# A change to a kernel

A Trainium2 kernel in raw Bass. Each change is traced through the code before it is run; then its result is given, and at the end why.

## The inputs

From the reference program:

~~~python
kernel_name = 'mk_adaln_d1_jaxref_r4_bd0e4c'
~~~

The reference program's inputs, by name, type and shape:

~~~text
L0_attn_hidden_states: float32 [4, 1024, 256]
L0_attn_Wq: float32 [256, 256]
L0_attn_Wk: float32 [256, 256]
L0_attn_Wv: float32 [256, 256]
L0_attn_Wg: float32 [256, 256]
L0_attn_Wo: float32 [256, 256]
L0_attn_lepe_w: float32 [256, 1, 5]
L0_attn_lepe_b: float32 [256]
L0_ffn_router_weight: float32 [32, 256]
L0_ffn_e_score_bias: float32 [32]
L0_ffn_gate_up_proj: float32 [32, 256, 256]
L0_ffn_down_proj: float32 [32, 256, 128]
L0_ffn_shared_gate_w: float32 [256, 256]
L0_ffn_shared_up_w: float32 [256, 256]
L0_ffn_shared_down_w: float32 [256, 256]
L0_c: float32 [4, 256]
L0_wmod: float32 [256, 1536]
~~~

## The kernel

This version passes the check below. Parts that the changes do not touch are left out, as marked.

~~~python
from contextlib import ExitStack
import numpy as np
import concourse.bass as bass
from concourse import mybir
F32 = mybir.dt.float32
I32 = mybir.dt.int32
U32 = mybir.dt.uint32
ALU = mybir.AluOpType
ACT = mybir.ActivationFunctionType
AX_X = mybir.AxisListType.X
PE, DVE, ACTE, SP = mybir.EngineType.PE, mybir.EngineType.DVE, mybir.EngineType.Activation, mybir.EngineType.SP
P = 128
B, S, D = 4, 1024, 256
H, DK = 8, 32
HW = DK // 2
C = D // P
# ... lines 17 to 19 left out
HALF = 512
HALVES = S // HALF
TPH = HALF // P
PAIRS = TILES // 2
T = B * S
# ... lines 25 to 27 left out
E, I, TOPK = 32, 128, 6
WCOLS = C * 2 * I + D
DOWN = C * 2 * I
# ... lines 31 to 36 left out
ROW = D + 2 * E
REGION = T + P
BLOCKS = T * TOPK // P + E
OUT_ROWS = TOPK * T
BUF = 8
# ... lines 42 to 45 left out
BY_DVE = [[k for k in range(TOPK) if k not in by_pe] for by_pe in BY_PE]
# ... lines 47 to 52 stand in the diff
BEFORE = 5
LAST, AMONG = [BEFORE], [BEFORE + 1, BEFORE + 2]
TAIL = [0, 1, 2, LAST[0], 3, 4] + AMONG
UNIT = PART // 2
UNITS = [(i, n) for i in AMONG for n in range(PART // UNIT)]
assert sorted(TAIL) == list(range(PARTS))
CLEAR = FIN - 1
FULL = (T - S) * TOPK // P - E
assert FULL == BLOCKS // 2 and FULL % UNROLL == 0
FIRST_UNIT = FULL // UNROLL - len(UNITS)
UNIT_LOADS = FIRST_UNIT * LAPS
def adaln_block_kernel(nc, x, w_q, w_k, w_v, w_g, w_o, lepe_w, lepe_b, w_router, e_bias, w_experts,
                       w_sg, w_su, w_sd, c_t, w_mod, rope_dim, consts, rank_consts, out):
    ctx = ExitStack()
    with ctx:
        def sb(name, shape, dt=F32):
            return ctx.enter_context(nc.sbuf_tensor(name, shape, dt))
        def psum(name, shape):
            return ctx.enter_context(nc.psum_tensor(name, shape, F32))
        def sem(name):
            return ctx.enter_context(nc.semaphore(name))
        rows = nc.dram_tensor("expert_rows", ((E + 1) * REGION, ROW), F32, kind="Internal").ap()
        h2_cols = nc.dram_tensor("h2_cols", (PARTS - 2, P, C, HALF), F32, kind="Internal").ap()
        outs = nc.dram_tensor("expert_outs", (OUT_ROWS, D), F32, kind="Internal").ap()
        ps_narrow = psum("ps_narrow", [P, 2, 512])
        ps_wide = psum("ps_wide", [P, 2, 2, 512])
        ps_kv = psum("ps_kv", [P, C, 512])
# ... lines 80 to 82 left out
        ident = cst[:, 0:P]
# ... lines 84 to 88 left out
        before = rcst[:, 0:P]
        ones = rcst[:, P:2 * P]
        base1 = rcst[:, 2 * P:2 * P + E]
        tok0 = rcst[:, 2 * P + E:2 * P + E + TILES]
        block_no = rcst[0:E, 2 * P + E + TILES:2 * P + E + TILES + FULL]
        ended = rcst[0:E, 2 * P + E + TILES + FULL:2 * P + E + TILES + 2 * FULL]
        pad_no = rcst[:, 2 * P + E + TILES + BLOCKS:2 * P + E + TILES + BLOCKS + 1]
        pad_row = sb("pad_row", [P, ROW])
        seen = sb("seen", [P, TILES + 1, E])
        ecol = sb("ecol", [E, 8])
        ecol_i = sb("ecol_i", [E, 4], I32)
        table = sb("table", [1, 2, BLOCKS], I32)
        pad_f = sb("pad_f", [1, E])
# ... lines 102 to 108 stand in the diff
            n = int(np.prod(shape))
            o = at[0] if overlay is None else overlay
            if overlay is None:
                at[0] += n
            assert o + n <= ARENA, (o, n)
            v = arena[0:rows_, o:o + n]
            if len(shape) == 2:
                v = v.rearrange("p (a b) -> p a b", a=shape[0])
            if len(shape) == 3:
                v = v.rearrange("p (a b c) -> p a b c", a=shape[0], b=shape[1])
            return v
        wall = take(E, WCOLS)
        wall_end = at[0]
        at[0] = 0
        fin = [[take(PART, D) for _ in range(TOPK)] for _ in range(FIN)]
        assert at[0] <= wall_end and CLEAR * PART * TOPK * D <= (E - 1) * WCOLS
        at[0] = 0
# ... lines 126 to 157 left out
        at[0] = max(at[0], wall_end)
# ... lines 159 to 162 left out
        yb_first = take(BUF, D, overlay=h2t_at)
# ... lines 164 to 166 left out
        wgu = take(4, DOWN, overlay=h2_at)
# ... lines 168 to 172 left out
        routing_at = at[0]
# ... lines 174 to 180 left out
        psm = take(TILES)
# ... lines 182 to 185 left out
        comb = take(TILES, E)
        counted_at = at[0]
        mask, planes, not_first = (take(TILES, E) for _ in range(3))
        slot8 = take(TILES, 8)
        tok = take(TILES)
        tab_of = [take(3, FULL, overlay=left_at, rows_=1), take(3, FULL, overlay=counted_at, rows_=1)]
# ... lines 192 to 201 stand in the diff
        ring_at = at[0]
        xb = take(BUF, ROW)
        hrow_even = take(TILES, ROW, overlay=ring_at)
        assert BUF == TILES
        at[0] = max(at[0], ring_at + 2 * C * HALF)
        hrows = [hrow_even, hrow_odd]
        LATE_AT = h1_at - C * HALF
# ... lines 209 to 223 stand in the diff
        shared_cols = [[i[:, c, :] for c in range(C)] if i is not None else in_two for i in shared_in]
        mid = ([late[0], late[2]] + [take(C, HALF, overlay=h2_at + i * C * HALF) for i in range(2)]
               + [tail_in[1], take(C, HALF, overlay=h2_at)])
        rope_rows = take(2, TILES, HW, overlay=rope_at)
        moments = take(TPH, 6, overlay=rope_at + 2 * TILES * HW)
        mean_var = take(TPH, 2, overlay=rope_at + 2 * TILES * HW + TPH * 6)
# ... lines 230 to 236 stand in the diff
        s_stored = sem("s_padding_block_and_h2_stored")
# ... lines 238 to 246 left out
        s_pad_row = sem("s_pad_row")
# ... lines 248 to 274 left out
        s_mask, s_rank, s_taken, s_slot = sem("s_chosen"), sem("s_ranked"), sem("s_ranks_taken"), sem("s_slots")
# ... lines 276 to 282 stand in the diff
        s_table = sem("s_table")
        s_xb = [sem(f"s_block_in{i}") for i in range(BUF)]
# ... lines 285 to 290 stand in the diff
        s_fin = [sem(f"s_outputs_in{i}") for i in range(PARTS)]
        s_fin_pe = [sem(f"s_outputs_in_for_tensor{i}") for i in range(PARTS)]
        s_acc, s_read, s_res = sem("s_planes_summed"), sem("s_planes_read"), sem("s_result")
        summed = [ps_narrow, ps_kv]
# ... lines 295 to 309 left out
        def out_banks(hf):
# ... lines 311 to 319 stand in the diff
                sp.dma_start(x2[:, hf * TPH:(hf + 1) * TPH, :], x_v[0][:, hf * TPH:(hf + 1) * TPH, :]).then_inc(s_x_first[hf], 16)
# ... lines 321 to 329 left out
            sp.wait_ge(s_pad_row, 1)
            sp.dma_start(rows[E * REGION:E * REGION + P, :], pad_row[:]).then_inc(s_stored, 16)
            def keep_h2(b):
                sp.wait_ge(s_h2t, (b + 1) * PAIRS)
                for hf in range(HALVES):
                    sp.dma_start(h2_cols[b * HALVES + hf], h2t[:, :, hf * HALF:(hf + 1) * HALF]).then_inc(s_stored, 16)
# ... lines 336 to 352 left out
            for e in range(EARLY):
                sp.dma_start(wall[:, e], w_experts[:, e]).then_inc(s_wall, 16)
            sp.wait_ge(s_x2, B * HALVES)
            for e in range(EARLY, E - LATE):
                sp.dma_start(wall[:, e], w_experts[:, e]).then_inc(s_wall, 16)
            sp.wait_ge(s_sd, 2)
            for e in range(E - LATE, E):
                sp.dma_start(wall[:, e], w_experts[:, e]).then_inc(s_wall, 16)
            def write_padding(e):
                first = nc.values_load(pad_at[0:1, e:e + 1], engines=(SP,), min_val=0, max_val=E * REGION - P,
                                       skip_runtime_bounds_check_because="an expert has no more rows than there are tokens")
                sp.dma_start(rows[bass.ds(first, P), :], pad_row[:]).then_inc(s_pad, 16)
            def first_row_of(j):
                return nc.values_load(table[0:1, 1, bass.ds(j, 1)], engines=(SP,), min_val=0, max_val=E * REGION,
                                      skip_runtime_bounds_check_because="rows are kept within the padding block when the table is made")
            def load_blocks(g, first_round):
# ... lines 369 to 376 stand in the diff
            first_padded = HALFWAY - -(-E // PADS)
            sp.wait_ge(s_table, 1)
# ... lines 379 to 381 left out
            for g in range(1, HALFWAY):
                load_blocks(g, False)
                if g == UNIT_LOADS:
                    sp.wait_ge(s_table, 3)
# ... lines 386 to 388 left out
                if 0 <= at_expert < E:
                    if at_expert == 0:
                        sp.wait_ge(s_table, 2)
                    for e in range(at_expert, min(at_expert + PADS, E)):
                        write_padding(e)
            sp.wait_ge(s_table, 3)
# ... lines 395 to 398 left out
            def load_ahead(u):
                sp.dma_start(xb_end[:, u, :], rows[bass.ds(first_row_of(BLOCKS - BUF + u), P), :]).then_inc(s_xb_end[u], 16)
# ... lines 401 to 403 left out
            for g in range(HALFWAY + 1, HALFWAY + 1 + BUF):
                load_blocks(g, False)
                load_ahead(g - HALFWAY - 1)
                if g == HALFWAY + 1:
                    sp.wait_ge(s_ud, len(UNITS))
# ... lines 409 to 412 left out
            def load_planes(n):
                if n >= FIN:
                    sp.wait_ge(s_res, n - FIN + 1)
                first = ORDER[TAIL[n]] * PART * P
# ... lines 417 to 419 left out
            for u in range(UNROLL):
                sp.wait_ge(s_put[u], written[u])
            for n in range(CLEAR):
# ... lines 423 to 429 stand in the diff
        def _(pool):
            last_row = nc.gpsimd.to_reg(E * REGION - 1)
            last_out = nc.gpsimd.to_reg(OUT_ROWS - 1)
# ... lines 433 to 437 left out
            def scatter_rows(b, first, end):
                for n in range(first, end):
                    scatter_row(b, n)
# ... lines 441 to 519 left out
            pool.wait_ge(s_sd, BEFORE - 1)
            scatter_rows(B - 1, 3, 6)
            pool.wait_ge(s_su, BEFORE)
            scatter_rows(B - 1, 6, 9)
# ... lines 524 to 539 stand in the diff
                    scatter_row(B - 1, n)
        @block.scalar
        def _(act):
# ... lines 543 to 546 left out
            def shared_silu(i):
                act.wait_ge(s_sg, i + 1)
                nc.scalar.activation(mid[i], ps_wide[:, 0], ACT.Silu).then_inc(s_sgs, 1)
# ... lines 550 to 729 left out
                    copy_h1(b + 1, 3)
# ... lines 731 to 772 stand in the diff
                act.dma_start(out_v[:, tiles, :], x2[:, tiles, :]).then_inc(s_out, 16)
# ... lines 774 to 778 left out
        def _(pe):
            mm = nc.tensor.matmul
# ... lines 781 to 799 left out
            def second_columns():
                for m in range(2 * C):
                    for c in range(C):
                        first = 3 * D + m * P
# ... lines 804 to 825 left out
            def shared_down(i):
                pe.wait_ge(s_sm, i + 1)
                if i:
                    pe.wait_ge(s_sx, i)
# ... lines 830 to 836 left out
            def shared_down_onto(i, into):
                pe.wait_ge(s_sm, i + 1)
                for t in range(PART):
                    for c in range(C):
                        last = mm(into[:, t // 2, (t % 2) * D:(t % 2 + 1) * D], mid[i][:, c, t * P:(t + 1) * P],
                                  wsd[:, c, :], start=False, stop=(t % 2 == 1 and c == C - 1))
# ... lines 843 to 866 stand in the diff
                def turn(src, ready, done, first, p):
                    pe.wait_ge(ready, first + p + 1)
# ... lines 869 to 872 left out
                    last.then_inc(done, 1)
# ... lines 874 to 887 left out
                def turn_rows(p):
# ... lines 889 to 894 left out
                    for i in range(2):
                        tok = slice((2 * p + i) * P, (2 * p + i + 1) * P)
# ... lines 897 to 900 left out
                def project_rows(w, lhs, hf, slot, done):
                    for i in range(TPH):
                        for c in range(C):
                            first = (hf * TPH + i) * P
# ... lines 905 to 957 left out
                if front:
# ... lines 959 to 1010 left out
                    else:
                        project(wg, h1t, 1, 1, s_gp)
# ... lines 1013 to 1021 stand in the diff
                    pe.wait_ge(s_taken, b)
                    pe.wait_ge(s_table, 1)
# ... lines 1024 to 1044 left out
                if front:
# ... lines 1046 to 1072 left out
                    nc.tensor.transpose(ps_wide[:, 0, 1, 0:P], rden, ident).then_inc(s_rdt, 1)
# ... lines 1074 to 1093 left out
                    pe.wait_ge(s_o, b * HALVES + 2)
# ... lines 1095 to 1124 stand in the diff
                if n:
# ... lines 1126 to 1137 stand in the diff
                    for c in range(C):
# ... lines 1139 to 1156 stand in the diff
            shared_gate(4)
# ... lines 1158 to 1180 stand in the diff
                shares = TAIL[n] in LAST
# ... lines 1182 to 1188 left out
                last.then_inc(s_acc, 1)
# ... lines 1190 to 1198 stand in the diff
                sum_planes(n)
        @block.vector
        def _(dve):
            v = nc.vector
            linked = [0]
            def link(ins):
                ins.then_inc(s_link, 1)
                linked[0] += 1
                dve.wait_ge(s_link, linked[0])
# ... lines 1208 to 1275 left out
            def body(b, front, back, follows):
# ... lines 1277 to 1341 left out
                def take_ranks():
                    dve.wait_ge(s_rank, b)
                    v.tensor_tensor(comb, ps_narrow[:, 1, 0:TILES * E].rearrange("p (t e) -> p t e", e=E),
                                    base1[:, None, :].to_broadcast(wide), ALU.add).then_inc(s_taken, 1)
                    dve.wait_ge(s_taken, b + 1)
                    link(v.tensor_tensor(comb, comb, mask, ALU.mult))
                def slots():
# ... lines 1349 to 1355 left out
                    v.tensor_scalar(slot_i[:, :, 0:TOPK], slot8[:, :, 0:TOPK], -1.0, None, ALU.add)
                    link(v.tensor_tensor(comb, prob, mask, ALU.mult))
                    link(v.tensor_reduce(psm, comb, AX_X, ALU.add))
                def rows_of_slots():
# ... lines 1360 to 1369 stand in the diff
                    for j in taps:
                        for c in range(C):
                            last = v.scalar_tensor_tensor(lepe[:, c], vt[:, c, j:j + S], lw[:, c, j:j + 1], lepe[:, c],
                                                          ALU.mult, ALU.add)
# ... lines 1374 to 1388 left out
                def spread_rden():
                    dve.wait_ge(s_rdt, b + 1)
                    v.tensor_tensor(rden_x, ps_wide[0:TILES * H, 0, 1:2, 0:P].to_broadcast([TILES * H, TILES, P]),
                                    tile_mask[:, :, None].to_broadcast([TILES * H, TILES, P]), ALU.mult).then_inc(s_rdx, 1)
                def close_o(hf):
# ... lines 1394 to 1400 left out
                    v.tensor_tensor(num[:, hf], num[:, hf], gt[:, :, hf * HALF:(hf + 1) * HALF], ALU.mult).then_inc(s_o, 1)
                def gate_projection():
                    v.tensor_tensor(wo_g, wo, mod_row[:, b:b + 1, 0, :].to_broadcast([P, C, D]), ALU.mult).then_inc(s_wg, 1)
                def sum_v():
                    dve.wait_ge(s_tap, b + 1)
                    v.tensor_tensor(vsum, vsum_h[:, :, 0], vsum_h[:, :, 1], ALU.add).then_inc(s_vsum, 1)
                wide = [P, TILES, E]
                first = b == 0
                hurry, tabled = front and back, front and back and not follows
                if first:
                    rotate(0, 0, 1)
# ... lines 1412 to 1419 stand in the diff
                    dve.wait_ge(s_qk, 2)
# ... lines 1421 to 1433 left out
                elif hurry:
# ... lines 1435 to 1452 left out
                    spread_rden()
# ... lines 1454 to 1460 stand in the diff
                    softmax()
# ... lines 1462 to 1468 left out
                if front:
                    close_o(0)
                    close_o(1)
                    if hurry:
# ... lines 1473 to 1490 stand in the diff
                    v.tensor_tensor(ecol[:, 4:5], ecol[:, 3:4], ecol[:, 2:3], ALU.subtract).then_inc(s_nb, 1)
                else:
                    v.tensor_copy(ecol[:, 0:1], ei[:, 1:2]).then_inc(s_nb, 1)
# ... lines 1494 to 1509 stand in the diff
                    v.tensor_scalar(ecol[:, 6:7], ecol[:, 2:3], -1.0, None, ALU.mult)
# ... lines 1511 to 1537 stand in the diff
                by_tile = ps_kv[:, 0].rearrange("p (t d) -> p t d", d=D)
                first_tile = ORDER[i] * PART + at * UNIT
# ... lines 1540 to 1581 stand in the diff
                for k in BY_DVE[n][1:]:
                    link(v.tensor_tensor(f[0], f[0], f[k], ALU.add))
            def close(n):
# ... lines 1585 to 1587 left out
                v.tensor_tensor(f[0], f[0], summed[n % 2][:].rearrange("p a (t d) -> p (a t) d", d=D), ALU.add).then_inc(s_read, 1)
                dve.wait_ge(s_read, n + 1)
                link(v.tensor_tensor(f[0], f[0], gate_of(ORDER[TAIL[n]]), ALU.mult))
                v.tensor_tensor(part, part, f[0], ALU.add).then_inc(s_res, 1)
# ... lines 1592 to 1652 left out
~~~

## The check

Each version is built for the chip and then run in the instruction-level simulator with its race detector on. The run must end, and the outputs must be finite and agree with the reference within bounds. A version can fail by a data race, a semaphore race, a deadlock, NaN or inf, wrong values, a read of memory that it has not written, or a refusal by the build. The simulator fills memory that was never written with NaN and refuses most reads of bytes that still belong to an earlier tile. The race detector takes semaphore waits and drains, with what follows from them, as order. Queue order serves between TensorE's matmuls and transposes, except in the row-tile case below; on another engine it does not order a compute instruction's write after an earlier compute instruction's read, whatever the distance. It also counts as data races, when nothing orders them, two engines on one PSUM bank and 32-partition quadrant, reads included; two matmuls from different row tiles of one tiling mode into one bank and quadrant; and two Pool instructions in which different Q7 cores both read or both write the same 16 partitions, the cores being counted from each operand's start partition. A wait on an engine's compute instruction covers its earlier compute instructions. Most reads of SBUF or PSUM bytes last written under another tensor's name are refused, padding included.

## Change 1, to the kernel above

~~~diff
--- before.py
+++ after.py
@@ -47,6 +47,12 @@
 EVERY = 3
 LAPS = 2
 UNROLL = LAPS * BUF
+DUO = 2
+DUOS = BLOCKS // DUO
+DUOS_OF = UNROLL // DUO
+AT_ONCE = 8
+OUTS = UNROLL - 2
+METAS = UNROLL + BUF
 PART = TPH
 PARTS = NT // PART
 ORDER = [0, 1, PARTS - 2, PARTS - 1] + list(range(2, PARTS - 2))
@@ -102,7 +108,7 @@
         pad_at = sb("pad_at", [1, E], I32)
         put_f = sb("put_f", [1, UNROLL])
         put_at = sb("put_at", [1, 2, UNROLL], I32)
-        ARENA = 40576
+        ARENA = 40544
         arena = sb("arena", [P, ARENA])
         at = [0]
         def take(*shape, overlay=None, rows_=P):
@@ -192,10 +198,10 @@
         started = take(FULL, overlay=counted_at + 3 * FULL, rows_=E)
         assert left_at + 3 * FULL <= left_at + TILES * (E + 2) + TILES * 8
         routing_end, at[0] = at[0], routing_at
-        xbt = take(2, C * P)
-        hsil = take(2, P)
-        hmid = take(2, P)
-        at[0] = max(at[0], routing_end, routing_at + 4 * C * P + C * HALF + C * UNIT * P)
+        xbt = take(2, DUO * C * P)
+        hid = take(2, DUO * P)
+        blocks_end = at[0]
+        at[0] = max(at[0], routing_end, blocks_end + C * HALF)
         wsg = take(C, D)
         wsu = take(C, D)
         wsd = take(C, D)
@@ -209,15 +215,14 @@
         LATE = E - LATE_AT // WCOLS
         late = [take(C, HALF, overlay=LATE_AT + i * C * HALF) for i in range(3)]
         xb_end = take(BUF, ROW, overlay=hrow_at)
-        in_ranks = take(C, HALF, overlay=routing_at + 4 * C * P)
-        assert routing_at + 4 * C * P + C * HALF <= routing_end
+        in_ranks = take(C, HALF, overlay=blocks_end)
         tail_at = at[0]
         tail_in = [take(C, HALF) for _ in range(2)]
-        yb_second = take(BUF, D, overlay=tail_at)
-        yb = [(yb_second if u // BUF else yb_first)[:, u % BUF, :] for u in range(UNROLL)]
+        yb_second = take(OUTS - BUF, D, overlay=tail_at)
+        yb = [(yb_second if u // BUF else yb_first)[:, u % BUF, :] for u in range(OUTS)]
         rope_at = at[0]
         in_rope = take(HALF)
-        unit_mid = take(C, UNIT * P, overlay=routing_at + 4 * C * P + C * HALF)
+        unit_mid = take(C, UNIT * P, overlay=tail_at + (OUTS - BUF) * D)
         in_two = [rcst[:, 0:HALF], in_rope]
         shared_in = ([late[2], late[1]] + [h2t[:, :, hf * HALF:(hf + 1) * HALF] for hf in range(HALVES)]
                      + [tail_in[0], in_ranks, in_ranks, None])
@@ -230,7 +235,8 @@
         slots_i = [sb(f"slot_i{n}", [P, TILES, TOPK], U32) for n in range(2)]
         spare_v, spare_a = sb("spare_v", [P, 1]), sb("spare_a", [P, 4])
         s_spare = sem("s_spare_zeroed")
-        dest = sb("dest", [P, UNROLL], U32)
+        meta = sb("meta", [P, METAS, 2])
+        meta_i = meta[:].bitcast(U32)
         s_w_mod, s_w_proj, s_w = sem("s_modulation_in"), sem("s_projections_in"), sem("s_weights_in")
         s_x_first, s_x_rest = [sem(f"s_x_first_in{hf}") for hf in range(HALVES)], sem("s_x_rest_in")
         s_w_gates, s_xhat_v = sem("s_gates_in"), sem("s_xhat_by_vector")
@@ -276,7 +282,7 @@
         s_sg, s_sgs = sem("s_shared_gate"), sem("s_shared_silu")
         s_su, s_sm = sem("s_shared_up"), sem("s_shared_mid")
         s_sd, s_sx = sem("s_shared_down"), sem("s_shared_added")
-        s_ug, s_us = sem("s_unit_gate_up"), sem("s_unit_silu")
+        s_ug, s_us, s_uu = sem("s_unit_gate"), sem("s_unit_silu"), sem("s_unit_up")
         s_um, s_ud, s_ux = sem("s_unit_mid"), sem("s_unit_down"), sem("s_unit_added")
         s_cnt, s_nb, s_end, s_cmp, s_find = (sem("s_counted"), sem("s_blocks_of"), sem("s_ends"), sem("s_compared"),
                                              sem("s_found"))
@@ -285,6 +291,7 @@
         s_xb_end = [sem(f"s_last_block_in{i}") for i in range(BUF)]
         s_xbt, s_xbc = sem("s_block_transposed"), sem("s_block_copied")
         s_gu, s_hs, s_hm = sem("s_gate_up"), sem("s_silu"), sem("s_mid")
+        s_meta = sem("s_weights_and_rows_kept")
         s_wgu = sem("s_block_weights_copied")
         s_y, s_yc = sem("s_down"), sem("s_down_weighted")
         s_put = [sem(f"s_outputs_put{i}") for i in range(UNROLL)]
@@ -311,9 +318,15 @@
             return ps_kv[:] if hf else ps_wide[:, 0]
         def row_bank(p):
             return ps_narrow[:, 1 if p in (0, 3) else 0]
-        def expert_of(engine, j):
-            return nc.values_load(table[0:1, 0, bass.ds(j, 1)], engines=(engine,), min_val=0, max_val=E - 1,
-                                  skip_runtime_bounds_check_because="the table's experts are kept under E when it is made")
+        def experts_from(engine, j):
+            return nc.values_load_multi_w_load_instructions(
+                table[0:1, 0, j:j + AT_ONCE], engines=(engine,), min_val=0, max_val=E - 1,
+                skip_runtime_bounds_check_because="the table's experts are kept under E when it is made")[1]
+        def unit_at(p):
+            n = p // DUOS_OF - FIRST_UNIT
+            return n if 0 <= n < len(UNITS) else None
+        def gate_up_bank(p):
+            return ps_kv[:, 1] if p % 3 == 2 else ps_wide[:, 0, p % 3]
         @block.sync
         def _(sp):
             for hf in range(HALVES):
@@ -369,8 +382,8 @@
                 for u in range(BUF):
                     j = g * BUF + u
                     at_row = first_row_of(j)
-                    if not first_round:
-                        sp.wait_ge(s_yc, j - BUF + 1)
+                    if not first_round and u % DUO == 0:
+                        sp.wait_ge(s_meta, (j - BUF) // DUO + 1)
                     sp.dma_start(xb[:, u, :], rows[bass.ds(at_row, P), :]).then_inc(s_xb[u], 16)
             HALFWAY = FULL // BUF
             PADS = 3
@@ -423,7 +436,7 @@
                 load_planes(n)
             for u in range(UNROLL):
                 sp.wait_ge(s_put[u], 16 * ROUNDS // LAPS)
-            sp.wait_ge(s_y, BLOCKS)
+            sp.wait_ge(s_y, DUOS)
             for n in range(CLEAR, PARTS):
                 load_planes(n)
         @block.gpsimd
@@ -524,16 +537,14 @@
             pool.wait_ge(s_sd, BEFORE)
             scatter_rows(B - 1, 9, 11)
             pool.wait_ge(s_gu, 1)
-            scatter_rows(B - 1, 11, 12)
+            scatter_rows(B - 1, 11, 14)
             pool.wait_ge(s_gu, 2)
-            scatter_rows(B - 1, 12, 14)
-            pool.wait_ge(s_gu, 4)
             scatter_rows(B - 1, 14, AHEAD)
             for j in range(BLOCKS):
                 u = j % UNROLL
                 pool.wait_ge(s_yc, j + 1)
-                nc.gpsimd.indirect_dma_start(outs, bass.IndirectOffsetOnAxis(ap=dest[:, u:u + 1], axis=0),
-                                             yb[u], None, bounds_check=last_out,
+                nc.gpsimd.indirect_dma_start(outs, bass.IndirectOffsetOnAxis(ap=meta_i[:, j % METAS, 1:2], axis=0),
+                                             yb[j % OUTS], None, bounds_check=last_out,
                                              oob_is_err=False).then_inc(s_put[u], 16)
                 n = AHEAD + j // EVERY
                 if j % EVERY == EVERY - 1 and n < TILES * TOPK:
@@ -731,42 +742,40 @@
             rounds(act, body)
             for i in range(2, BEFORE):
                 shared_silu(i)
-            def copy_block(j, u):
-                act.wait_ge(s_xbt, j + 1)
-                nc.scalar.copy(xbt[:, u % 2, :], ps_narrow[:, u % 2, 0:C * P]).then_inc(s_xbc, 1)
-            def silu(j, u):
-                act.wait_ge(s_gu, j + 1)
-                nc.scalar.activation(hsil[:, u % 2, :], ps_wide[:, 0, u % 2, 0:P], ACT.Silu).then_inc(s_hs, 1)
-            def copy_weights(j, u):
-                e = expert_of(ACTE, j)
-                return nc.scalar.copy(wgu[:, u % 4:u % 4 + 1, :], wall[:, bass.ds(e, 1), 0:DOWN])
+            def copy_rows_of(p):
+                act.wait_ge(s_xbt, p + 1)
+                nc.scalar.copy(xbt[:, p % 2, :], ps_narrow[:, p % 2]).then_inc(s_xbc, 1)
+            def silu(p):
+                if p < 2:
+                    act.wait_ge(s_gu, p + 1)
+                else:
+                    act.wait_ge(s_y, p - 1)
+                nc.scalar.activation(hid[:, p % 2, :], gate_up_bank(p)[:, 0:DUO * P], ACT.Silu).then_inc(s_hs, 1)
+            expert = {}
+            def copy_weights(p):
+                for j in range(p * DUO, (p + 1) * DUO):
+                    if j % AT_ONCE == 0:
+                        expert.update(zip(range(j, j + AT_ONCE), experts_from(ACTE, j)))
+                    last = nc.scalar.copy(wgu[:, j % 4:j % 4 + 1, :], wall[:, bass.ds(expert[j], 1), 0:DOWN])
+                return last
             def unit_silu(n):
                 act.wait_ge(s_ug, n + 1)
                 nc.scalar.activation(unit_mid, ps_kv[:, 0].rearrange("p (c n) -> p c n", c=C), ACT.Silu).then_inc(s_us, 1)
-            def steps(g, last, with_unit=False):
-                for u in range(UNROLL):
-                    j = g * UNROLL + u
-                    if not (last and u == UNROLL - 1):
-                        copy_block(j + 1, u + 1)
-                    if not (last and u >= UNROLL - 3):
-                        copy_weights(j + 3, u + 3)
-                    silu(j, u)
-                    if u == 7 and with_unit:
-                        unit_silu(g - FIRST_UNIT)
-            G = BLOCKS // UNROLL
             act.wait_ge(s_slot, B + 1)
-            copy_block(0, 0)
             act.wait_ge(s_wall, 16 * E)
             act.wait_ge(s_sd, 4)
-            copy_weights(0, 0).then_inc(s_wgu, 1)
-            copy_weights(1, 1)
-            copy_weights(2, 2)
-            steps(0, False)
-            for g in range(1, G // 2):
-                steps(g, False, g >= FIRST_UNIT)
-            for g in range(G // 2, G - 1):
-                steps(g, False)
-            steps(G - 1, True)
+            copy_weights(0).then_inc(s_wgu, 1)
+            copy_rows_of(0)
+            copy_weights(1)
+            copy_rows_of(1)
+            for p in range(DUOS):
+                if p + 2 < DUOS:
+                    act.wait_ge(s_xbt, p + 3)
+                    copy_weights(p + 2)
+                    copy_rows_of(p + 2)
+                silu(p)
+                if unit_at(p) is not None and p % DUOS_OF == 1:
+                    unit_silu(unit_at(p))
             def put_out(n):
                 act.wait_ge(s_res, n + 1)
                 tiles = slice(ORDER[TAIL[n]] * PART, (ORDER[TAIL[n]] + 1) * PART)
@@ -843,24 +852,24 @@
                 return last
             def count(late_half, ps):
                 pe.wait_ge(s_slot, B + late_half)
-                last = mm(ps[0:E, 1, 0:1], seen[:, 0, :], ones[:, 0:1], start=True, stop=True)
+                last = mm(ps[0:E, 0:1], seen[:, 0, :], ones[:, 0:1], start=True, stop=True)
                 if late_half:
-                    last = mm(ps[0:1, 1, E:2 * E], ones[:, 0:1], seen[:, 0, :], start=True, stop=True)
+                    last = mm(ps[0:1, E:2 * E], ones[:, 0:1], seen[:, 0, :], start=True, stop=True)
                 last.then_inc(s_cnt, 1)
             def starts(late_half, ps):
                 pe.wait_ge(s_nb, late_half + 1)
-                last = mm(ps[0:E, 1, 1:2], before[0:E, 0:E], ecol[:, 4 * late_half:4 * late_half + 1], start=True, stop=True)
+                last = mm(ps[0:E, 1:2], before[0:E, 0:E], ecol[:, 4 * late_half:4 * late_half + 1], start=True, stop=True)
                 if late_half:
-                    last = mm(ps[0:1, 1, 2:3], ones[0:E, 0:1], ecol[:, 4:5], start=True, stop=True)
+                    last = mm(ps[0:1, 2:3], ones[0:E, 0:1], ecol[:, 4:5], start=True, stop=True)
                 last.then_inc(s_end, 1)
             def find(late_half, ps):
                 pe.wait_ge(s_cmp, late_half + 1)
-                mm(ps[0:1, 1, P:P + FULL], ones[0:E, 0:1], ended, start=True, stop=True)
+                mm(ps[0:1, P:P + FULL], ones[0:E, 0:1], ended, start=True, stop=True)
                 if late_half:
-                    mm(ps[0:1, 1, 2 * P:2 * P + FULL], ecol[:, 3:4], ended, start=True, stop=False)
-                    last = mm(ps[0:1, 1, 2 * P:2 * P + FULL], ecol[:, 6:7], started, start=False, stop=True)
+                    mm(ps[0:1, 2 * P:2 * P + FULL], ecol[:, 3:4], ended, start=True, stop=False)
+                    last = mm(ps[0:1, 2 * P:2 * P + FULL], ecol[:, 6:7], started, start=False, stop=True)
                 else:
-                    last = mm(ps[0:1, 1, 2 * P:2 * P + FULL], ecol[:, 0:1], ended, start=True, stop=True)
+                    last = mm(ps[0:1, 2 * P:2 * P + FULL], ecol[:, 0:1], ended, start=True, stop=True)
                 last.then_inc(s_find, 1)
             def body(b, front, back, follows):
                 a = b - 1
@@ -1013,9 +1022,9 @@
                         second_columns()
                 if not front:
                     shared_gate(0)
-                    starts(0, ps_narrow)
+                    starts(0, ps_narrow[:, 1])
                     shared_up(0)
-                    find(0, ps_narrow)
+                    find(0, ps_narrow[:, 1])
                     shared_gate(1)
                     shared_down(0)
                     pe.wait_ge(s_rdx, b)
@@ -1095,30 +1104,51 @@
                     project_out(1)
                     if tabled:
                         pe.wait_ge(s_hrow, 1 + a * PAIRS + PAIRS)
-                        count(0, ps_narrow)
+                        count(0, ps_narrow[:, 1])
             rounds(pe, body)
-            def turn_block(n, u, ends):
-                if ends:
-                    pe.wait_ge(s_xb_end[u], 16)
-                else:
-                    pe.wait_ge(s_xb[u], (n + 1) * 16)
-                rows_in = xb_end if ends else xb
-                for c in range(C):
-                    last = nc.tensor.transpose(ps_narrow[:, u % 2, c * P:(c + 1) * P], rows_in[:, u, c * P:(c + 1) * P], ident)
+            def turn_blocks(p):
+                for i in range(DUO):
+                    j = p * DUO + i
+                    u, ends = j % BUF, j >= BLOCKS - BUF
+                    if ends:
+                        pe.wait_ge(s_xb_end[u], 16)
+                    else:
+                        pe.wait_ge(s_xb[u], (j // BUF + 1) * 16)
+                    rows_in = xb_end if ends else xb
+                    for c in range(C):
+                        last = nc.tensor.transpose(ps_narrow[:, p % 2, (i * C + c) * P:(i * C + c + 1) * P],
+                                                   rows_in[:, u, c * P:(c + 1) * P], ident)
                 last.then_inc(s_xbt, 1)
-            def gate_up(j, u):
-                pe.wait_ge(s_xbc, j + 1)
-                for half in range(2):
+            def gate_up(p):
+                pe.wait_ge(s_xbc, p + 1)
+                bank = gate_up_bank(p)
+                for i in range(DUO):
+                    for half in range(2):
+                        for c in range(C):
+                            first = c * 2 * I + half * I
+                            last = mm(bank[:, (half * DUO + i) * P:(half * DUO + i + 1) * P],
+                                      wgu[:, (p * DUO + i) % 4, first:first + I],
+                                      xbt[:, p % 2, (i * C + c) * P:(i * C + c + 1) * P], start=(c == 0), stop=(c == C - 1))
+                if p < 2:
+                    last.then_inc(s_gu, 1)
+            expert = {}
+            def down(p):
+                pe.wait_ge(s_hm, p + 1)
+                for i in range(DUO):
+                    j = p * DUO + i
+                    if j % AT_ONCE == 0:
+                        expert.update(zip(range(j, j + AT_ONCE), experts_from(PE, j)))
+                    last = mm(ps_wide[:, 1, p % 2, i * D:(i + 1) * D], hid[:, p % 2, i * P:(i + 1) * P],
+                              wall[:, bass.ds(expert[j], 1), DOWN:DOWN + D], start=True, stop=True)
+                last.then_inc(s_y, 1)
+            def unit_side(w, n, done):
+                i, at = UNITS[n]
+                for m in range(C):
                     for c in range(C):
-                        first = c * 2 * I + half * I
-                        last = mm(ps_wide[:, 0, u % 2, half * P:(half + 1) * P], wgu[:, u % 4, first:first + I],
-                                  xbt[:, u % 2, c * P:(c + 1) * P], start=(c == 0), stop=(c == C - 1))
-                last.then_inc(s_gu, 1)
-            def down(j, e, u):
-                pe.wait_ge(s_hm, j + 1)
-                mm(ps_wide[:, 1, u % 2, 0:D], hmid[:, u % 2, :], wall[:, bass.ds(e, 1), DOWN:DOWN + D],
-                   start=True, stop=True).then_inc(s_y, 1)
-            def unit_gate_up(n):
+                        last = mm(ps_kv[:, 0, m * UNIT * P:(m + 1) * UNIT * P], w[:, c, m * P:(m + 1) * P],
+                                  shared_cols[i][c][:, at * UNIT * P:(at + 1) * UNIT * P], start=(c == 0), stop=(c == C - 1))
+                last.then_inc(done, 1)
+            def unit_gate(n):
                 i, at = UNITS[n]
                 if at == 0:
                     pe.wait_ge(s_h2p[i], 16 * C if shared_in[i] is None else 16)
@@ -1126,12 +1156,10 @@
                     pe.wait_ge(s_ux, n)
                 else:
                     pe.wait_ge(s_table, 3)
-                for a, w in enumerate((wsg, wsu)):
-                    for m in range(C):
-                        for c in range(C):
-                            last = mm(ps_kv[:, a, m * UNIT * P:(m + 1) * UNIT * P], w[:, c, m * P:(m + 1) * P],
-                                      shared_cols[i][c][:, at * UNIT * P:(at + 1) * UNIT * P], start=(c == 0), stop=(c == C - 1))
-                last.then_inc(s_ug, 1)
+                unit_side(wsg, n, s_ug)
+            def unit_up(n):
+                pe.wait_ge(s_us, n + 1)
+                unit_side(wsu, n, s_uu)
             def unit_down(n):
                 pe.wait_ge(s_um, n + 1)
                 for t in range(UNIT):
@@ -1139,18 +1167,6 @@
                         last = mm(ps_kv[:, 0, t * D:(t + 1) * D], unit_mid[:, c, t * P:(t + 1) * P], wsd[:, c, :],
                                   start=(c == 0), stop=(c == C - 1))
                 last.then_inc(s_ud, 1)
-            def steps(g, first, last, with_unit=False):
-                for u in range(UNROLL):
-                    j = g * UNROLL + u
-                    if not (last and u == UNROLL - 1):
-                        turn_block(g * LAPS + (u + 1) // BUF, (u + 1) % BUF, last and u + 1 >= UNROLL - BUF)
-                    gate_up(j, u)
-                    if u or not first:
-                        down(j - 1, expert_of(PE, j - 1), (u - 1) % 2)
-                    if u == 6 and with_unit:
-                        unit_gate_up(g - FIRST_UNIT)
-                    if u == 10 and with_unit:
-                        unit_down(g - FIRST_UNIT)
             shared_gate(3)
             shared_down(2)
             shared_up(3)
@@ -1158,23 +1174,29 @@
             shared_down(3)
             shared_up(4)
             shared_down(4)
-            turn_block(0, 0, False)
+            turn_blocks(0)
             pe.wait_ge(s_wall, 16 * E)
             pe.wait_ge(s_wgu, 1)
-            G = BLOCKS // UNROLL
-            steps(0, True, False)
-            pe.wait_ge(s_sx, BEFORE)
-            count(1, ps_kv)
-            for g in range(1, G // 2):
-                steps(g, False, False, g >= FIRST_UNIT)
-                if g == 1:
-                    starts(1, ps_kv)
-                if g == 2:
-                    find(1, ps_kv)
-            for g in range(G // 2, G - 1):
-                steps(g, False, False)
-            steps(G - 1, False, True)
-            down(BLOCKS - 1, expert_of(PE, BLOCKS - 1), (BLOCKS - 1) % 2)
+            turn_blocks(1)
+            for p in range(DUOS):
+                if p == 2:
+                    pe.wait_ge(s_sx, BEFORE)
+                gate_up(p)
+                if p + 2 < DUOS:
+                    turn_blocks(p + 2)
+                if p >= 2:
+                    down(p - 2)
+                at, n = p % DUOS_OF, unit_at(p)
+                if n is not None and at == 1:
+                    unit_gate(n)
+                if n is not None and at == 3:
+                    unit_up(n)
+                if n is not None and at == 5:
+                    unit_down(n)
+                if at == DUOS_OF - 1 and p < 3 * DUOS_OF:
+                    (count, starts, find)[p // DUOS_OF](1, ps_kv[:, 0])
+            down(DUOS - 2)
+            down(DUOS - 1)
             def sum_planes(n):
                 if n >= 2:
                     pe.wait_ge(s_read, n - 1)
@@ -1190,9 +1212,9 @@
             def shared_gate_up(i):
                 shared_gate(i)
                 shared_up(i)
-            pe.wait_ge(s_xbc, BLOCKS)
+            pe.wait_ge(s_xbc, DUOS)
             sum_planes(0)
-            pe.wait_ge(s_hm, BLOCKS)
+            pe.wait_ge(s_hm, DUOS)
             pe.wait_ge(s_yc, BLOCKS)
             shared_gate_up(LAST[0])
             for n in range(1, PARTS):
@@ -1360,10 +1382,11 @@
                     hrow = hrows[a % 2]
                     link(v.tensor_scalar(psm, psm, NORM_MIN, None, ALU.max))
                     link(v.reciprocal(psm, psm))
-                    v.tensor_tensor(hrow[:, :, D:D + E], comb, psm[:, :, None].to_broadcast(wide), ALU.mult)
+                    pairs = hrow[:, :, D:ROW].rearrange("p t (e n) -> p t e n", n=2)
+                    v.tensor_tensor(pairs[:, :, :, 0], comb, psm[:, :, None].to_broadcast(wide), ALU.mult)
                     link(v.tensor_tensor_scan(planes.rearrange("p t e -> p (t e)"), not_first.rearrange("p t e -> p (t e)"),
                                               mask.rearrange("p t e -> p (t e)"), 0.0, ALU.mult, ALU.add))
-                    link(v.scalar_tensor_tensor(hrow[:, :, D + E:ROW], planes, float(T), tok[:, :, None].to_broadcast(wide),
+                    link(v.scalar_tensor_tensor(pairs.bitcast(U32)[:, :, :, 1], planes, float(T), tok[:, :, None].to_broadcast(wide),
                                                 ALU.mult, ALU.add))
                     v.tensor_scalar(tok, tok, float(S), None, ALU.add).then_inc(s_slot, 1)
                 def convolve(taps):
@@ -1412,8 +1435,8 @@
                     dve.wait_ge(s_rope, 1)
                     rotate(0, 1, 2)
                     dve.wait_ge(s_w, WAIT_W)
-                    v.tensor_scalar(pad_row[:, D + E:ROW], pad_no.to_broadcast([P, E]), float(OUT_ROWS - T), None,
-                                    ALU.add).then_inc(s_pad_row, 1)
+                    v.tensor_scalar(pad_row[:, D:ROW].rearrange("p (e n) -> p e n", n=2).bitcast(U32)[:, :, 1],
+                                    pad_no.to_broadcast([P, E]), float(OUT_ROWS - T), None, ALU.add).then_inc(s_pad_row, 1)
                     for t in range(TILES):
                         v.tensor_scalar(tok[:, t:t + 1], tok0[:, 0:1], float(PART), float(t // PART * PART * P + t % PART - T),
                                         ALU.mult, ALU.add)
@@ -1454,7 +1477,7 @@
                     slots()
                 else:
                     shared_mid(0)
-                    make_table(0, ps_narrow)
+                    make_table(0, ps_narrow[:, 1])
                     dve.wait_ge(s_squares[1], b)
                     inverse_roots(SECOND_AT, SECOND_AT + 1)
                     shared_add(0)
@@ -1473,18 +1496,18 @@
                         rows_of_slots()
                     add_o(0)
                     if tabled:
-                        count_blocks(0, ps_narrow)
+                        count_blocks(0, ps_narrow[:, 1])
                     add_o(1)
                     if tabled:
-                        compare_blocks(0, ps_narrow)
+                        compare_blocks(0, ps_narrow[:, 1])
             def count_blocks(late_half, ps):
                 dve.wait_ge(s_cnt, late_half + 1)
                 ei = ecol_i[:, 2 * late_half:2 * late_half + 2]
                 if late_half:
                     v.tensor_scalar(put_f[:], block_no[0:1, 0:UNROLL], -1.0, float(FULL + UNROLL - 1), ALU.mult, ALU.add)
-                    link(v.tensor_tensor(pad_f[:], ps[0:1, 1, E:2 * E], base1[0:1, :], ALU.add))
+                    link(v.tensor_tensor(pad_f[:], ps[0:1, E:2 * E], base1[0:1, :], ALU.add))
                     v.tensor_scalar(pad_at[:], pad_f[:], -1.0, None, ALU.add).then_inc(s_table, 1)
-                link(v.tensor_scalar(ei[:, 0:1], ps[0:E, 1, 0:1], float(P - 1 if late_half else 0), None, ALU.add))
+                link(v.tensor_scalar(ei[:, 0:1], ps[0:E, 0:1], float(P - 1 if late_half else 0), None, ALU.add))
                 link(v.tensor_scalar(ei[:, 1:2], ei[:, 0:1], P.bit_length() - 1, None, ALU.arith_shift_right))
                 if late_half:
                     link(v.tensor_copy(ecol[:, 3:4], ei[:, 1:2]))
@@ -1494,16 +1517,16 @@
             def compare_blocks(late_half, ps):
                 dve.wait_ge(s_end, late_half + 1)
                 if late_half:
-                    v.tensor_scalar(put_at[:, 0, :], put_f[:], ps[0:1, 1, 2:3], None, ALU.add)
-                    link(v.tensor_copy(ecol[:, 7:8], ps[0:E, 1, 1:2]))
+                    v.tensor_scalar(put_at[:, 0, :], put_f[:], ps[0:1, 2:3], None, ALU.add)
+                    link(v.tensor_copy(ecol[:, 7:8], ps[0:E, 1:2]))
                     v.tensor_scalar(put_at[:, 1, :], put_at[:, 0, :], UNROLL.bit_length() - 1, 4, ALU.arith_shift_right,
                                     ALU.logical_shift_left)
                     link(v.tensor_tensor(ecol[:, 5:6], ecol[:, 7:8], ecol[:, 4:5], ALU.add))
                     v.tensor_scalar(started, block_no, ecol[:, 7:8], None, ALU.is_ge)
                     v.tensor_scalar(ended, block_no, ecol[:, 5:6], None, ALU.is_ge).then_inc(s_cmp, 1)
                 else:
-                    link(v.tensor_tensor(ecol[:, 1:2], ps[0:E, 1, 1:2], ecol[:, 0:1], ALU.add))
-                    link(v.tensor_scalar(ecol[:, 2:3], ps[0:E, 1, 1:2], -1.0, float(FULL), ALU.mult, ALU.add))
+                    link(v.tensor_tensor(ecol[:, 1:2], ps[0:E, 1:2], ecol[:, 0:1], ALU.add))
+                    link(v.tensor_scalar(ecol[:, 2:3], ps[0:E, 1:2], -1.0, float(FULL), ALU.mult, ALU.add))
                     v.tensor_scalar(ended, block_no, ecol[:, 1:2], None, ALU.is_ge).then_inc(s_cmp, 1)
                     link(v.tensor_scalar(ecol[:, 2:3], ecol[:, 2:3], 0.0, None, ALU.max))
                     link(v.tensor_tensor(ecol[:, 2:3], ecol[:, 2:3], ecol[:, 0:1], ALU.min))
@@ -1511,27 +1534,39 @@
             def make_table(late_half, ps):
                 dve.wait_ge(s_find, late_half + 1)
                 tab_f, to = tab_of[late_half], slice(late_half * FULL, (late_half + 1) * FULL)
-                f_e, f_before = ps[0:1, 1, P:P + FULL], ps[0:1, 1, 2 * P:2 * P + FULL]
+                f_e, f_before = ps[0:1, P:P + FULL], ps[0:1, 2 * P:2 * P + FULL]
                 v.tensor_scalar(table[:, 0, to], f_e, float(E - 1), None, ALU.min)
                 link(v.scalar_tensor_tensor(tab_f[:, 0, :], f_before, -1.0, block_no[0:1, :], ALU.mult, ALU.add))
                 link(v.tensor_scalar(tab_f[:, 1, :], tab_f[:, 0, :], float(P), None, ALU.mult))
                 link(v.scalar_tensor_tensor(tab_f[:, 2, :], f_e, float(REGION), tab_f[:, 1, :], ALU.mult, ALU.add))
                 v.tensor_scalar(table[:, 1, to], tab_f[:, 2, :], float(E * REGION), None, ALU.min).then_inc(s_table, 1)
             rounds(dve, body)
-            def middle(j, u):
-                dve.wait_ge(s_hs, j + 1)
-                v.tensor_tensor(hmid[:, u % 2, :], hsil[:, u % 2, :], ps_wide[:, 0, u % 2, P:2 * P], ALU.mult).then_inc(s_hm, 1)
-            def weigh(j, e, n, u, ends):
-                rows_in = xb_end if ends else xb
-                if not (isinstance(n, int) and n == 0):
-                    dve.wait_ge(s_put[u], n * 16)
-                v.tensor_copy(dest[:, u:u + 1], rows_in[:, u % BUF, bass.ds(e + D + E, 1)])
-                dve.wait_ge(s_y, j + 1)
-                v.tensor_scalar(yb[u], ps_wide[:, 1, u % 2, 0:D], rows_in[:, u % BUF, bass.ds(e + D, 1)], None,
-                                ALU.mult).then_inc(s_yc, 1)
+            def middle(p):
+                dve.wait_ge(s_hs, p + 1)
+                v.tensor_tensor(hid[:, p % 2, :], hid[:, p % 2, :], gate_up_bank(p)[:, DUO * P:2 * DUO * P],
+                                ALU.mult).then_inc(s_hm, 1)
+            expert = {}
+            def keep_meta(p):
+                if p < 4:
+                    dve.wait_ge(s_xbt, p + 1)
+                for j in range(p * DUO, (p + 1) * DUO):
+                    if j % AT_ONCE == 0:
+                        expert.update(zip(range(j, j + AT_ONCE), experts_from(DVE, j)))
+                    rows_in = xb_end if j >= BLOCKS - BUF else xb
+                    last = v.tensor_scalar(meta_i[:, j % METAS, :],
+                                           rows_in[:, j % BUF, bass.ds(expert[j] * 2 + D, 2)].bitcast(U32), 0, None, ALU.bitwise_or)
+                last.then_inc(s_meta, 1)
+            def weigh(p):
+                dve.wait_ge(s_y, p + 1)
+                for j in range(p * DUO, (p + 1) * DUO):
+                    if j >= OUTS:
+                        old = j - OUTS
+                        dve.wait_ge(s_put[old % UNROLL], (old // UNROLL + 1) * 16)
+                    v.tensor_scalar(yb[j % OUTS], ps_wide[:, 1, p % 2, j % DUO * D:(j % DUO + 1) * D], meta[:, j % METAS, 0:1],
+                                    None, ALU.mult).then_inc(s_yc, 1)
             def unit_multiply(n):
-                dve.wait_ge(s_us, n + 1)
-                v.tensor_tensor(unit_mid, unit_mid, ps_kv[:, 1].rearrange("p (c n) -> p c n", c=C), ALU.mult).then_inc(s_um, 1)
+                dve.wait_ge(s_uu, n + 1)
+                v.tensor_tensor(unit_mid, unit_mid, ps_kv[:, 0].rearrange("p (c n) -> p c n", c=C), ALU.mult).then_inc(s_um, 1)
             def unit_add(n):
                 i, at = UNITS[n]
                 dve.wait_ge(s_ud, n + 1)
@@ -1540,42 +1575,30 @@
                 part = x2[:, first_tile:first_tile + UNIT, :]
                 link(v.tensor_tensor(by_tile, by_tile, gate_of(ORDER[i])[:, 0:UNIT, :], ALU.mult))
                 v.tensor_tensor(part, part, by_tile, ALU.add).then_inc(s_ux, 1)
-            def steps(g, first, last, with_unit=False):
-                expert = {}
-                if not first:
-                    expert[-1] = expert_of(DVE, g * UNROLL - 1)
-                for u in range(UNROLL):
-                    j = g * UNROLL + u
-                    expert[u] = expert_of(DVE, j)
-                    middle(j, u)
-                    if u:
-                        weigh(j - 1, expert[u - 1], g, u - 1, last and u - 1 >= UNROLL - BUF)
-                    elif not first:
-                        weigh(j - 1, expert[-1], g - 1, UNROLL - 1, False)
-                    if u == 8 and with_unit:
-                        unit_multiply(g - FIRST_UNIT)
-                    if u == 12 and with_unit:
-                        unit_add(g - FIRST_UNIT)
-                return expert
-            G = BLOCKS // UNROLL
             shared_add(2)
             shared_mid(3)
             shared_add(3)
             shared_mid(4)
             shared_add(4)
-            steps(0, True, False)
-            count_blocks(1, ps_kv)
-            for g in range(1, G // 2):
-                steps(g, False, False, g >= FIRST_UNIT)
-                if g == 1:
-                    compare_blocks(1, ps_kv)
-                if g == 2:
-                    make_table(1, ps_kv)
-            dve.wait_ge(s_table, 3)
-            for g in range(G // 2, G - 1):
-                steps(g, False, False)
-            expert = steps(G - 1, False, True)
-            weigh(BLOCKS - 1, expert[UNROLL - 1], G - 1, UNROLL - 1, True)
+            keep_meta(0)
+            keep_meta(1)
+            for p in range(DUOS):
+                if p >= 2:
+                    weigh(p - 2)
+                middle(p)
+                if p == FULL // DUO - 2:
+                    dve.wait_ge(s_table, 3)
+                if p + 2 < DUOS:
+                    keep_meta(p + 2)
+                at, n = p % DUOS_OF, unit_at(p)
+                if n is not None and at == 4:
+                    unit_multiply(n)
+                if n is not None and at == 6:
+                    unit_add(n)
+                if at == DUOS_OF - 1 and p < 3 * DUOS_OF:
+                    (count_blocks, compare_blocks, make_table)[p // DUOS_OF](1, ps_kv[:, 0])
+            weigh(DUOS - 2)
+            weigh(DUOS - 1)
             def add_planes(n):
                 dve.wait_ge(s_fin[n], 16 * len(BY_DVE[n]))
                 f = fin[n % FIN]
~~~

### Trace

1. The hunks, in order.
 - Constants: DUO=2, DUOS=112, DUOS_OF=8, OUTS=14, METAS=24. With BLOCKS=224 and FULL=112, FIRST_UNIT=3.
 - ARENA shrinks by 32 words. `dest` (16 words) becomes `meta` (48 words).
 - `xbt` 2x512, `hid` 2x256. `in_ranks` moves to `blocks_end`, `unit_mid` to tail_at+1536, and `yb` has 14 slots.
 - Semaphores: s_uu and s_meta are new. s_y, s_hm, s_hs, s_xbc and s_xbt now count pairs.
 - Helpers: `experts_from`, `unit_at`, `gate_up_bank`.
 - SP: xb reload waits on s_meta, and s_y on DUOS. Pool: offsets from `meta_i`, data from `yb[j % OUTS]`.
 - ACT, PE and DVE block loops are rewritten. The late table moves to ps_kv[:, 0].
 - Expert row columns are interleaved as (weight, U32 destination); `pad_row` follows.

2. Space. `meta` adds 32 words and the arena gives 32 back. The old routing overlay ended at routing_at+1024+1024+512=2560; the new one ends at 1536+1024=2560. `yb_second` 6x256=1536 plus `unit_mid` 512 gives 2048, exactly the two `tail_in`. The arena's own slack is in left-out lines.

3. PSUM of turn_blocks. Pair p fills ps_narrow[:, p%2] with 4x128=512 columns. turn_blocks(p+2) comes after gate_up(p), whose `pe.wait_ge(s_xbc, p + 1)` proves the bank was copied. turn_blocks(1) comes after s_wgu, as the former second block did. Closed.

4. xbt and wgu. copy_rows_of(p+2) and copy_weights(p+2) reuse what gate_up(p) read. ACT first does `act.wait_ge(s_xbt, p + 3)`; turn_blocks(p+2) follows gate_up(p) on PE, so that read is complete. gate_up(p+2) needs the weights; its s_xbc wait covers the earlier copy_weights(p+2). The start (copy 0, rows 0, copy 1, rows 1) has no cycle, because copy 0 raises s_wgu before ACT's first s_xbt wait.

5. Gate/up banks. p=0,1,2 use ps_wide[:,0,0], ps_wide[:,0,1] and ps_kv[:,1]; p=3 returns to the first. middle(0) must be finished: down(0) at p=2 waits s_hm>=1 before gate_up(3). Generally down(p) precedes gate_up(p+3). p=2 first waits s_sx>=5, which releases ps_kv. Each c group closes before the next `start` clears bits; the Trainium skill's PSUM page says only bits are cleared, so finished columns keep their data.

6. silu(p), p>=2, waits s_y>=p-1, set by down(p-2), issued after gate_up(p). So both the bank's data and the old reader of hid[p%2] are covered. s_gu reaches 2, and Pool's printed waits ask for 1 and 2. middle(p) waits for silu(p), so DVE and ACT do not share a bank.

7. Down banks. down(p) reuses ps_wide[:,1,p%2] read by weigh(p-2). DVE runs weigh(p-2) before middle(p), and down(p) waits for s_hm>=p+1. Closed.

8. xb reuse. Does s_meta prove that PE has read the block? keep_meta(p<4) waits s_xbt explicitly. keep_meta(p+2) follows middle(p)'s s_hs wait; silu(p) follows copy_rows_of(p+2), which waited s_xbt>=p+3. Both transposes and DVE reads are covered. Load j=126 waits s_meta>=60, keep_meta(59), using blocks 118 and 119, loaded earlier. No cycle.

9. meta. DVE writes it and later reads it as a pointer scalar, which the skill's VectorE page says needs a wait on the same engine. keep_meta(p+2) precedes middle(p+2); down(p+2) waits for that, and weigh(p+2) waits for down(p+2). Ordered. Reuse: block j+24 is kept in DVE iteration j/2+10, while weigh(j+14) has already waited for put j. Both Pool's offset read and DVE's scalar read are over.

10. yb and s_put. weigh(14) waits s_put[0]>=16; weigh(30) waits s_put[0]>=32 for block 16. Put j+16 is issued after weigh(j+14) waited for put j, so two DMAs never share the semaphore in flight. The last count is 14*16 per semaphore.

11. Table. count, starts and find run after p=7, 15 and 23, and the DVE partners at the same p. SP waits s_table 2 around g=3 with blocks to 31 loaded; p=7 needs only block 19. At g=6 it waits s_table 3 with blocks to 55; p=23 needs block 51. DVE waits s_table 3 at p=54, before j=112 is read; ACT and PE get that order through block 112's load. 112 is a multiple of 8, so no group of experts straddles the halves.

12. Could the late scatters starve the second half? AHEAD>=14, so the latest scatter follows block 101: weigh(50), which needs PE iteration 52 and turn_blocks(54), blocks 108 and 109, below 112. No deadlock.

13. Units. n=0: gate p=25, silu p=25, up p=27 after s_us, multiply p=28 after s_uu, down p=29 after s_um, add p=30. The next gate waits s_ux. All use ps_kv[:,0]; gate_up uses bank 1. unit_mid overlies mid[4], whose reader shared_down(4) is earlier on PE than s_ug. unit 3 ends at p=54, and SP's s_ud wait of 4 is reachable.

14. Row layout. `meta_i` takes two words at e*2+D, and `bitwise_or` with 0 on U32 keeps raw bits (the skill's raw-bit mode). Expert 31 reads D+62 and D+63, inside ROW=320. Suspicion: experts before a token's first choice have planes=0, so tok, which carries -T, is negative and is now converted to U32. Those entries are never selected as an offset. If the conversion wraps, the bits resemble a float NaN in an F32 row that is copied by DMA; the Trainium skill does not say what a negative conversion gives. Left as a risk.

15. pad_row. The even words of D..ROW now carry weights. They must have been filled earlier; the fill is in a left-out line. Destinations pad_no+OUT_ROWS-T keep the former values. If the fill stopped at D+E, unwritten words would be stored; that cannot be read here.

16. `hid` reaches routing_at+1536, while `started` and tab_of[1] sit from counted_at and are live until p=23. The old assert with routing_end=counted_at+840 gives counted_at>=routing_at+1208 only; the lines that fix it are left out. in_ranks is loaded after s_table 3, which ends that use.

17. Tail. PE waits s_xbc 112 before ps_narrow is reused and s_hm 112 before ps_kv and ps_wide, which covers middle(110) on ps_kv[:,1]. SP waits s_y>=112, which down(111) reaches.

18. Weighing: no printed line shows a fault. The riskiest new access is the meta slot shared by DVE and Pool's offset read, closed by `dve.wait_ge(s_put[old % UNROLL], ...)`. What remains rests on unseen lines (the pad fill, counted_at) and the negative conversion. Forecast: it passes, with moderate doubt.

Verdict before the run: it passes the check (chance of passing: 66 in 100).

### Result

The version passed the check.

## Why change 1 passed

A near version failed with a data race:

~~~text
RaceCondition: Single-core race (core 0)
WRITE(arena) without proper synchronization with prior op READ(arena) which is PE instruction #849, but this WRITE is only synchronized with PE instructions through #848. The current op is SDMA packets on HWDGE queue of SP (qSPDynamicHW) engines 0,1,2,3,4,5,6,7,8,9,10,11,12,13,14,15 (#73 on engine 0).
Prior Instruction I-7446 :  PE Matmult wait:S[s_block_in0]>=16 out=[dt.float32@ps_narrow_set:[[1024, 128], [1, 128]]] in=[dt.float32@cst_set:[[524, 128], [1, 128]], dt.float32@arena_set+35424:[[40544, 128], [1, 128]]] start_tensor_calc=True stop_tensor_calc=True is_transpose=True tile_size=(128, 128) tile_position=(0, 0) 
[cut]
~~~

From that version to this one:

~~~diff
--- before.py
+++ after.py
@@ -1547,10 +1547,10 @@
                                 ALU.mult).then_inc(s_hm, 1)
             expert = {}
-            def keep_meta(p, alone_in):
+            def keep_meta(p):
+                if p < 4:
+                    dve.wait_ge(s_xbt, p + 1)
                 for j in range(p * DUO, (p + 1) * DUO):
                     if j % AT_ONCE == 0:
                         expert.update(zip(range(j, j + AT_ONCE), experts_from(DVE, j)))
-                    if alone_in:
-                        dve.wait_ge(s_xb[j % BUF], 16)
                     rows_in = xb_end if j >= BLOCKS - BUF else xb
                     last = v.tensor_scalar(meta_i[:, j % METAS, :],
@@ -1581,6 +1581,6 @@
             shared_mid(4)
             shared_add(4)
-            keep_meta(0, True)
-            keep_meta(1, True)
+            keep_meta(0)
+            keep_meta(1)
             for p in range(DUOS):
                 if p >= 2:
@@ -1590,5 +1590,5 @@
                     dve.wait_ge(s_table, 3)
                 if p + 2 < DUOS:
-                    keep_meta(p + 2, p < 2)
+                    keep_meta(p + 2)
                 at, n = p % DUOS_OF, unit_at(p)
                 if n is not None and at == 4:
~~~

The weakest place is the early release of `xb`. SP used to wait on `s_yc`, set by `weigh`, which follows `s_y` and so PE's transposes of that block. It now waits `sp.wait_ge(s_meta, (j - BUF) // DUO + 1)`, set by DVE's copy of two words, while PE transposes the same block independently.

For pairs 0 and 1, kept before the loop, only `if p < 4: dve.wait_ge(s_xbt, p + 1)` puts PE's reads before `s_meta`. `s_xbt` is set by the last transpose of the pair. Later pairs get the order through `middle(p)`: its `s_hs` comes from `silu(p)`, behind `act.wait_ge(s_xbt, p + 3)`.

The near version called `keep_meta(0, True)`, which waited only on `s_xb[j % BUF]`: DVE knew the block had arrived, not that PE had read it. The message names PE's transpose I-7446, waiting `S[s_block_in0]>=16` and reading the arena, against an SP-queue DMA write ordered only through PE #848, not #849. The write is likely block 8's load into slot 0; its line is not named. The deciding rule, from the check and the message, is that a DMA's write needs a chain of waits or drains covering every earlier read of those bytes by an engine's compute instructions.

The trace in hindsight. The forecast was right. Step 8 decided it: it asked whether `s_meta` proves that PE has read the block, and closed the question with the explicit `s_xbt` wait, whose need the near run confirms, and the `s_hs` chain, which the pass bears out. No step's conclusion is false, but steps 9 and 10 number `weigh` by block, although it takes a pair: block 14 is handled in `weigh(7)` and block 30 in `weigh(15)`. Step 18 ranked the shared `meta` slot as riskiest, while the near failure lay at the `xb` release. Steps 14, 15 and 16 leaned on an unstated conversion, the unseen `pad_row` fill and the unseen `counted_at`; the pass settles all three for the simulator, and the negative conversion on a chip is not run.

To carry over. When a buffer's release moves from a late semaphore to an earlier one, check that the new one still follows every engine that reads the buffer, above all in the first trips before the loop's own chain of waits exists.
